# Attention-input transposes for blocks 1 to 4 moved from the tensor engine to a DRAM spread plus vector-engine block transposes, with related scheduling changes on all engines

A Trainium2 kernel in raw Bass, reviewed for correctness before it was run.

## The reference

~~~python
import numpy as np
import jax
import jax.numpy as jnp
def _softmax(x, axis=-1):
    return jax.nn.softmax(x, axis=axis)
def _gelu(x):
    return jax.nn.gelu(x, approximate=True)
def _silu(x):
    return jax.nn.silu(x)
def _sigmoid(x):
    return jax.nn.sigmoid(x)
def _layernorm(x, axis=-1, eps=1e-05):
    m = jnp.mean(x, axis=axis, keepdims=True)
    v = jnp.var(x, axis=axis, keepdims=True)
    return (x - m) / jnp.sqrt(v + eps)
def _scatter_add(tgt, idx, src, axis=0):
    return tgt.at[idx].add(src)
def _segment_sum(src, seg, n):
    return jax.ops.segment_sum(src, seg, n)
kernel_name = 'mk_macaron_d1_jaxref_r4_5633aa'
def setup_inputs(seed: int=0):
    np.random.seed(seed)
    _w = jnp.asarray
    def _L0_attn_setup():
        import math
        import jax, jax.numpy as jnp
        import numpy as np
        EMB = 256
        HEADS = 16
        HEAD_DIM = EMB // HEADS
        def _srms_norm(x, eps=1e-12):
            dtype = x.dtype
            xf = x.astype(jnp.float32)
            scale = 1.0 / math.sqrt(x.shape[-1])
            n = jnp.linalg.norm(xf * scale, axis=-1, keepdims=True)
            return (xf / jnp.maximum(n, eps)).astype(dtype)
        key = jax.random.key(seed)
        ks = jax.random.split(key, 6)
        b, l = (4, 1024)
        x = jax.random.normal(ks[0], (b, l, EMB), dtype=jnp.float32)
        std = math.sqrt(2.0 / (EMB + EMB))
        Wq = jax.random.normal(ks[1], (EMB, EMB), dtype=jnp.float32) * std
        Wk = jax.random.normal(ks[2], (EMB, EMB), dtype=jnp.float32) * std
        Wv = jax.random.normal(ks[3], (EMB, EMB), dtype=jnp.float32) * std
        Wu = jax.random.normal(ks[4], (EMB, EMB), dtype=jnp.float32) * std
        Wo = jax.random.normal(ks[5], (EMB, EMB), dtype=jnp.float32) * std
        return {'x': x, 'Wq': Wq, 'Wk': Wk, 'Wv': Wv, 'Wu': Wu, 'Wo': Wo}
    _L0_attn_in = _L0_attn_setup()
    def _L0_ffn_setup():
        import jax, jax.numpy as jnp
        import numpy as np
        DIM = 256
        def _reference_tuple_inner(x, W_r, W_k, W_v, mu_r, mu_k):
            B, T, C = x.shape
            x_prev = jnp.concatenate([jnp.zeros((B, 1, C), x.dtype), x[:, :-1, :]], axis=1)
            xr = mu_r * x + (1.0 - mu_r) * x_prev
            xk = mu_k * x + (1.0 - mu_k) * x_prev
            r = jax.nn.sigmoid(jnp.einsum('btc,dc->btd', xr, W_r))
            k = jnp.einsum('btc,dc->btd', xk, W_k)
            k_act = jnp.square(jax.nn.relu(k))
            out = r * jnp.einsum('btc,dc->btd', k_act, W_v)
            new_state = x[:, -1, :]
            return (out, new_state)
        key = jax.random.key(seed)
        ks = jax.random.split(key, 6)
        B, T, C = (8, 512, DIM)
        x = jax.random.normal(ks[0], (B, T, C), dtype=jnp.float32)
        s = 1.0 / np.sqrt(C)
        W_r = jax.random.uniform(ks[1], (C, C), jnp.float32, -s, s)
        W_k = jax.random.uniform(ks[2], (C, C), jnp.float32, -s, s)
        W_v = jax.random.uniform(ks[3], (C, C), jnp.float32, -s, s)
        mu_r = jax.random.uniform(ks[4], (C,), jnp.float32)
        mu_k = jax.random.uniform(ks[5], (C,), jnp.float32)
        return {'x': x, 'W_r': W_r, 'W_k': W_k, 'W_v': W_v, 'mu_r': mu_r, 'mu_k': mu_k}
    _L0_ffn_in = _L0_ffn_setup()
    _d = {'L0_attn_x': _L0_attn_in['x'], 'L0_attn_Wq': _L0_attn_in['Wq'], 'L0_attn_Wk': _L0_attn_in['Wk'], 'L0_attn_Wv': _L0_attn_in['Wv'], 'L0_attn_Wu': _L0_attn_in['Wu'], 'L0_attn_Wo': _L0_attn_in['Wo'], 'L0_ffn_W_r': _L0_ffn_in['W_r'], 'L0_ffn_W_k': _L0_ffn_in['W_k'], 'L0_ffn_W_v': _L0_ffn_in['W_v'], 'L0_ffn_mu_r': _L0_ffn_in['mu_r'], 'L0_ffn_mu_k': _L0_ffn_in['mu_k']}
    _x0 = _d['L0_attn_x']
    _d['L0_attn_x'] = jax.random.normal(jax.random.fold_in(jax.random.key(seed), 1), (2, 2048, 256), dtype=_x0.dtype)
    del _x0
    return _d
def reference(L0_attn_x, L0_attn_Wq, L0_attn_Wk, L0_attn_Wv, L0_attn_Wu, L0_attn_Wo, L0_ffn_W_r, L0_ffn_W_k, L0_ffn_W_v, L0_ffn_mu_r, L0_ffn_mu_k):
    def _L0_attn_ref(x, Wq, Wk, Wv, Wu, Wo):
        import math
        import jax, jax.numpy as jnp
        import numpy as np
        EMB = 256
        HEADS = 16
        HEAD_DIM = EMB // HEADS
        def _srms_norm(x, eps=1e-12):
            dtype = x.dtype
            xf = x.astype(jnp.float32)
            scale = 1.0 / math.sqrt(x.shape[-1])
            n = jnp.linalg.norm(xf * scale, axis=-1, keepdims=True)
            return (xf / jnp.maximum(n, eps)).astype(dtype)
        b, l, d = x.shape
        h, hd = (HEADS, HEAD_DIM)
        scale = math.sqrt(hd)
        def proj(W):
            return jnp.einsum('bld,ed->ble', x, W).reshape(b, l, h, hd).transpose(0, 2, 1, 3)
        q = jax.nn.relu(proj(Wq)) / scale
        k = jax.nn.relu(proj(Wk)) / scale
        v = proj(Wv)
        u = jax.nn.silu(proj(Wu))
        kv = jnp.einsum('bhlk,bhlv->bhkv', k, v)
        out = jnp.einsum('bhlk,bhkv->bhlv', q, kv)
        out = _srms_norm(out) * u
        out = out.transpose(0, 2, 1, 3).reshape(b, l, d)
        return jnp.einsum('bld,ed->ble', out, Wo)
    def _L0_ffn_ref(x, W_r, W_k, W_v, mu_r, mu_k):
        import jax, jax.numpy as jnp
        import numpy as np
        DIM = 256
        def _reference_tuple_inner(x, W_r, W_k, W_v, mu_r, mu_k):
            B, T, C = x.shape
            x_prev = jnp.concatenate([jnp.zeros((B, 1, C), x.dtype), x[:, :-1, :]], axis=1)
            xr = mu_r * x + (1.0 - mu_r) * x_prev
            xk = mu_k * x + (1.0 - mu_k) * x_prev
            r = jax.nn.sigmoid(jnp.einsum('btc,dc->btd', xr, W_r))
            k = jnp.einsum('btc,dc->btd', xk, W_k)
            k_act = jnp.square(jax.nn.relu(k))
            out = r * jnp.einsum('btc,dc->btd', k_act, W_v)
            new_state = x[:, -1, :]
            return (out, new_state)
        return _reference_tuple_inner(x, W_r, W_k, W_v, mu_r, mu_k)[0]
    x = L0_attn_x
    x = x + 0.5 * _L0_ffn_ref(_layernorm(x, axis=-1), L0_ffn_W_r, L0_ffn_W_k, L0_ffn_W_v, L0_ffn_mu_r, L0_ffn_mu_k)
    x = x + _L0_attn_ref(_layernorm(x, axis=-1), L0_attn_Wq, L0_attn_Wk, L0_attn_Wv, L0_attn_Wu, L0_attn_Wo)
    x = x + 0.5 * _L0_ffn_ref(_layernorm(x, axis=-1), L0_ffn_W_r, L0_ffn_W_k, L0_ffn_W_v, L0_ffn_mu_r, L0_ffn_mu_k)
    return x
_drawn_inputs = setup_inputs
def setup_inputs(seed=0):
    import zlib
    import numpy as np
    out = dict(_drawn_inputs(seed))
    spreads = {}
    factors = {'L0_ffn_W_r': 3.453, 'L0_ffn_mu_r': 7.118}
    for name, (base, spread) in spreads.items():
        noise = np.random.default_rng([zlib.crc32(name.encode()), seed]).standard_normal(out[name].shape)
        drawn = base * np.exp(spread * noise) if base else spread * noise
        out[name] = jnp.asarray(drawn.astype(out[name].dtype))
    for name, factor in factors.items():
        out[name] = (out[name] * factor).astype(out[name].dtype)
    return out
~~~

## The kernel before

This version passed the check below.

Parts that the change does not touch are left out, as marked.

~~~python
from contextlib import ExitStack
import concourse.bass as bass
from concourse import mybir
F32 = mybir.dt.float32
F32R = mybir.dt.float32r
I32 = mybir.dt.int32
ALU = mybir.AluOpType
ACT = mybir.ActivationFunctionType
AX_X = mybir.AxisListType.X
P = 128
D = 256
HALVES = D // P
HEAD = 16
HEADS = D // HEAD
TILES = 4
BLOCK = TILES * P
ROW = TILES * D
BANK = 512
LN_EPS = 1e-5
NORM_EPS = 1e-12
RSQRT_MAGIC = 0x5F3759DF
STEP_SCALE = 0.375 ** 0.2
CUBIC_B = -2.2515998
CUBIC_C = 2.281366
HELD = 5
PAD = 48
FFN_W = ("ffn_k", "ffn_r", "ffn_v")
ATT_W = ("k", "u", "q")
SUMMED = ATT_W + ("v",)
FFN = [(1, b) for b in range(8)] + [(2, b) for b in range(8)]
def macaron(nc, x, w_t, mu_r, mu_k, out):
    tokens = x.shape[0]
    batches, seq = 2, tokens // 2
    NB = tokens // BLOCK
    BB = seq // BLOCK
    assert x.shape[1] == D and NB == 8 and BB == 4
    with ExitStack() as ctx:
        def sb(name, shape, dt=F32):
            return ctx.enter_context(nc.sbuf_tensor(name, shape, dt))
        def sem(name):
            return ctx.enter_context(nc.semaphore(name))
# ... lines 42 to 108 left out
        psK = ctx.enter_context(nc.psum_tensor("psK", [P, 2, BANK], F32))
        psRV = ctx.enter_context(nc.psum_tensor("psRV", [P, 2, BANK], F32))
        psA = ctx.enter_context(nc.psum_tensor("psA", [P, 2, BANK], F32))
        psX = ctx.enter_context(nc.psum_tensor("psX", [P, 2, BANK], F32))
# ... lines 113 to 130 left out
        s_ffn_lo = [sem(f"s_ffn_lo_{name}") for name in FFN_W]
        s_att_hi = sem("s_att_hi")
        s_att_lo = sem("s_att_lo")
        s_bnA = sem("s_bnA")
        s_aggA = sem("s_aggA")
        s_mvA = sem("s_mvA")
        s_lnA = sem("s_lnA")
        s_xn = sem("s_xn")
        s_xn0 = sem("s_xn0")
        s_tA = sem("s_tA")
        s_spread = [sem(f"s_spread_{g}") for g in range(2)]
        s_quads = [sem(f"s_quads_{g}") for g in range(2)]
        s_prev = sem("s_prev")
        s_mix = sem("s_mix")
        s_halo = sem("s_halo")
        s_hi_k = sem("s_hi_k")
        s_hi_r = sem("s_hi_r")
        s_lo_k = sem("s_lo_k")
        s_lo_r = sem("s_lo_r")
        s_k = sem("s_k")
        s_relu = sem("s_relu")
        s_act_hi = sem("s_act_hi")
        s_sq = sem("s_sq")
        s_act = sem("s_act")
        s_act_lo = sem("s_act_lo")
# ... lines 156 to 205 left out
        NEWTON_OPS = 8
        LAST = len(FFN) - 1
        FROM_PSUM = 13
        SHARED = 12
        def lows(n):
            return 2 * n - (n >= SHARED)
        def psum_squares(n):
            return 2 * (n - NB + 1) - (n >= SHARED)
        def row(tile, block, start=0, n=ROW):
            return tile[:, block * ROW + start:block * ROW + start + n]
        def tile_row(tile, block, t):
            return row(tile, block, t * D, D)
        def q_half(a, m):
# ... lines 219 to 227 left out
        def normalized(n, t):
# ... lines 229 to 231 left out
            return (s_xn0 if vector else s_xn), tiles.index((n, t)) + 1
        def parts(n):
            return 2 * (n - 1)
        def mix_of(n, rk, h):
            if n == 0 and rk == 1:
                return gout[:].rearrange("p t d -> p (t d)")[:, h * BLOCK:(h + 1) * BLOCK]
            return mix[:, rk, h, :]
        def prev_part(n, rk, h):
            return mix_part(n, rk, h) + n
        TURNED = range(3, 7)
        QUAD = 32
        QUADS = P // QUAD
        quads = squares[:].rearrange("p g e -> p (g e)")
        spread = nc.dram_tensor("spread", [len(TURNED), 2, QUADS, P, P], F32).ap()
        def half(g):
            return slice(g * D, (g + 1) * D)
        def first_rows(g, h):
            return (psA, psRV)[g][:, h, 0:D]
        def gate_of(n):
            if n > NB and n % 2:
                return k_tok[:].rearrange("p (g t) d -> p g (t d)", g=2)
            return gate[:]
        APART = (13, 14)
        def value_of(n):
            return psX if n in APART else psRV
        def last_of(t):
            return (psA, psK)[t % 2][:, t // 2, 0:D]
        def first_r_bank(g):
            return (psX, psRV)[g][:, 1, :]
        def mean_of(name):
# ... lines 262 to 266 left out
            return psX[:, 0, half * D:(half + 1) * D]
        def by_head(ap):
            return ap.rearrange("p (g e) -> p g e", e=HEAD)
        def norm_half(engine, g):
# ... lines 271 to 280 left out
        def _(sp):
# ... lines 282 to 285 left out
            def store_x(b):
                sp.wait_ge(s_x3, 2 * (b + 1))
                sp.dma_start(out[b * BLOCK:(b + 1) * BLOCK, :].rearrange("(t p) d -> p t d", p=P),
                             row(xs, b).rearrange("p (t d) -> p t d", t=TILES)).then_inc(s_out, 16)
            for t in (0, 2):
                sp.dma_start(tile_row(xs, 0, t), x[t * P:(t + 1) * P, :]).then_inc(s_x0[t], 16)
            sp.dma_start(raw_ffn[:, 0, :, :], weight_rows("ffn_k")).then_inc(s_w_in["ffn_k"], 16)
            load_x(1)
            sp.dma_start(raw_ffn[:, 1, :, :], weight_rows("ffn_r")).then_inc(s_w_in["ffn_r"], 16)
            sp.dma_start(raw_att[:, 0, :, :], weight_rows("k")).then_inc(s_w_in["k"], 16)
            sp.dma_start(raw_att[:, 1, :, :], weight_rows("u")).then_inc(s_w_in["u"], 16)
            sp.dma_start(raw_ffn_v[:], weight_rows("ffn_v")).then_inc(s_w_in["ffn_v"], 16)
            sp.dma_start(raw_att[:, 2, :, :], weight_rows("q")).then_inc(s_w_in["q"], 16)
            sp.dma_start(wv[:], weight_rows("v")).then_inc(s_w_in["v"], 16)
            load_x(2)
            sp.dma_start(wo[:], weight_rows("o")).then_inc(s_w_in["o"], 16)
            for b in range(3, NB):
                load_x(b)
            for k, n in enumerate(TURNED):
                for g in range(2):
                    sp.wait_ge(*normalized(n, 2 * g + 1))
                    sp.dma_start(spread[k, g].rearrange("j p (q f) -> p q j f", f=QUAD),
                                 xn[:, 2 * g:2 * g + 2, :].rearrange("p t (h j f) -> p (t h) j f", h=HALVES, j=QUADS)
                                 ).then_inc(s_spread[g], 16)
                if k > 0:
                    sp.wait_ge(s_tA, 2 * n)
                for g in range(2):
                    sp.wait_ge(s_spread[g], 16 * (k + 1))
                    sp.dma_start(quads[:, g * BANK:(g + 1) * BANK],
                                 spread[k, g].rearrange("j (c i) e -> (j c) (i e)", i=QUADS)).then_inc(s_quads[g], 16)
            for b in range(NB - 1):
                store_x(b)
            for t in range(TILES):
                sp.wait_ge((s_x3_even, s_x3_odd)[t % 2], t // 2 + 1)
                sp.dma_start(out[(NB - 1) * BLOCK + t * P:(NB - 1) * BLOCK + (t + 1) * P, :],
                             tile_row(xs, NB - 1, t)).then_inc(s_out, 16)
            sp.wait_ge(s_out, 16 * (NB - 1 + TILES))
        @block.gpsimd
        def _(pool):
            nc.gpsimd.memset(ident[:], 0.0).then_inc(s_const, 1)
# ... lines 326 to 360 left out
            def k_low(n):
                for h in range(HALVES):
                    pool.wait_ge(s_hi_k, parts(n) + h + 1)
                    nc.gpsimd.tensor_tensor(mix_k_lo[:, h, :], mix[:, 0, h, :], mix_k_hi[:, h, :].bitcast(F32),
                                            ALU.subtract).then_inc(s_lo_k, 1)
            def r_low(n, halves=range(HALVES)):
                for h in halves:
                    pool.wait_ge(s_hi_r, parts(n) + h + 1)
                    nc.gpsimd.tensor_tensor(mix_r_lo[:, h, :], mix[:, 1, h, :], mix_r_hi[:, h, :].bitcast(F32),
                                            ALU.subtract).then_inc(s_lo_r, 1)
            def act_squares(n):
                for h in range(HALVES):
                    pool.wait_ge(s_act_hi, parts(n) + h + 1)
                    nc.gpsimd.tensor_tensor(act_k[:, h, :], act_k[:, h, :], act_k[:, h, :],
                                            ALU.mult).then_inc(s_sq, 1)
            def act_low(n, squares=True):
                if squares:
                    act_squares(n)
                for h in range(HALVES):
                    pool.wait_ge(s_sq, parts(n) + h + 1)
                    nc.gpsimd.tensor_tensor(act_lo[:, h, :], act_k[:, h, :], act_hi[:, h, :].bitcast(F32),
                                            ALU.subtract).then_inc(s_act_lo, 1)
            def weights_low(which):
                for i in which:
                    pool.wait_ge(s_att_hi, i + 1)
                    nc.gpsimd.tensor_tensor(att_lo[:, :, i, :], raw_att[:, i, :, :],
                                            att_hi[:, :, i, :].bitcast(F32),
                                            ALU.subtract).then_inc(s_att_lo, 1)
            def weight_sum(name):
                pool.wait_ge(s_w_in[name], 16)
                w = wv[:] if name == "v" else raw_att[:, ATT_W.index(name)]
                nc.gpsimd.tensor_tensor(wsum[:, SUMMED.index(name), :], w[:, 0, :], w[:, 1, :],
                                        ALU.add).then_inc(s_wsum, 1)
            def x1_low(a):
                for g in range(2):
                    pool.wait_ge(s_x1hi, a)
                    nc.gpsimd.tensor_tensor(x1_lo[:, g * BANK:(g + 1) * BANK], row(xs, a, g * BANK, BANK),
                                            x1_hi[:, g * BANK:(g + 1) * BANK].bitcast(F32),
                                            ALU.subtract).then_inc(s_x1lo, 1)
            def kt_low(a):
                for g in range(2):
                    pool.wait_ge(s_kt_hi, 2 * (a - 1) + g + 1)
                    tiles = slice(2 * g, 2 * g + 2)
                    nc.gpsimd.tensor_tensor(k_lo[:, tiles, :], k_tok[:, tiles, :], k_hi[:, tiles, :].bitcast(F32),
                                            ALU.subtract).then_inc(s_kt_lo, 1)
            def norm_second(j):
                pool.wait_ge(s_rn, j + 1)
                pool.wait_ge(s_gu, 2 * j + 2)
                norm_half(nc.gpsimd, 1).then_inc(s_gn1, 1)
            def act_low_12():
                pool.wait_ge(s_act_12, 1)
                nc.gpsimd.tensor_tensor(act_lo[:, 1, :], act_k[:, 1, :], act_hi[:, 1, :].bitcast(F32),
                                        ALU.subtract).then_inc(s_act_lo_12, 1)
            def act_low2(n):
                for h in range(HALVES):
                    pool.wait_ge(s_act, 2 * (n - NB) + h + 1)
                    nc.gpsimd.tensor_tensor(act_lo[:, h, :], act_k[:, h, :], act_hi[:, h, :].bitcast(F32),
                                            ALU.subtract).then_inc(s_act_lo, 1)
            def add_ffn2(n):
                b = FFN[n][1]
# ... lines 421 to 424 left out
            def ffn_weight_low(i):
                pool.wait_ge(s_ffn_hi, i + 1)
                nc.gpsimd.tensor_tensor(ffn_lo[:, i, :, :], raw_of(i), ffn_hi[:, i, :, :].bitcast(F32),
                                        ALU.subtract).then_inc(s_ffn_lo[i], 1)
            for g in range(2):
                pool.wait_ge(s_aggA, 2 * g + 2)
# ... lines 431 to 444 left out
            r_low(1, (0,))
            scales_a(2)
            weights_low((0,))
            pool.wait_ge(*normalized(2, 2))
            weights_low((1, 2))
            scales_b(0)
            for i in range(1, 6):
                act_low(i)
                scales_a(i + 2)
                k_low(i + 1)
                if i > 1:
                    kt_low(i - 1)
                scales_b(i)
                x1_low(i)
                if i == 1:
                    weight_sum("v")
                if i == 2:
                    pool.wait_ge(s_wo_hi, 1)
                    nc.gpsimd.tensor_tensor(wo_lo[:], wo[:], wo_hi[:].bitcast(F32), ALU.subtract).then_inc(s_wo_lo, 1)
            norm_second(0)
            act_low(6)
            k_low(7)
            kt_low(5)
            scales_b(6)
            x1_low(6)
            scales_a(8)
            norm_second(1)
            act_low(7)
            kt_low(6)
            scales_b(7)
            x1_low(7)
# ... lines 476 to 495 left out
            scales_a(15)
            pool.wait_ge(s_lo_k, parts(15))
            r_low(14)
            add_ffn2(12)
            add_ffn2(13)
            pool.wait_ge(s_lo_r, 2 * (len(FFN) - 1))
            add_ffn2(14)
            for t in (0, 2):
# ... lines 504 to 507 left out
        def _(act):
            for t in (1, 3):
                act.dma_start(tile_row(xs, 0, t), x[t * P:(t + 1) * P, :]).then_inc(s_x0[t], 16)
            for rk, given in enumerate((mu_k, mu_r)):
                act.dma_start(mu_rows[rk:rk + 1, :], given.rearrange("p h -> (p h)").unsqueeze(0)).then_inc(s_mu_in, 16)
            def ffn_weight_high(i):
                act.wait_ge(s_w_in[FFN_W[i]], 16)
                nc.scalar.activation(ffn_hi[:, i, :, :], raw_of(i), ACT.Identity).then_inc(s_ffn_hi, 1)
            def att_weight_high(i):
                act.wait_ge(s_wcen, i + 1)
                nc.scalar.activation(att_hi[:, :, i, :], raw_att[:, i, :, :],
                                     ACT.Identity).then_inc(s_att_hi, 1)
            def normalize(n, tiles=range(TILES)):
                b = FFN[n][1]
                act.wait_ge(s_lnA, 3 * n)
                if n > 0:
                    act.wait_ge(s_tA, 2 * n)
                for t in tiles:
                    if t in xn_vector.get(n, ()):
                        continue
                    nc.scalar.activation(xn[:, t, :], tile_row(xs, b, t), ACT.Identity,
                                         bias=shiftA[:, t:t + 1], scale=rstdA[:, t:t + 1]).then_inc(s_xn, 1)
            def first_column(n):
                stage, b = FFN[n]
                act.wait_ge(s_halo, n + 1)
                if n == 0:
                    for rk, m in enumerate((mix[:, 0, :, 0], gout[:].rearrange("p (h t) d -> p h (t d)", h=HALVES)[:, :, 0])):
                        nc.scalar.activation(m, halo[:, 0, rk, :], ACT.Copy).then_inc(s_prev0, 1)
                    return
                nc.scalar.activation(mix[:, :, :, 0], halo[:, 0 if b % BB == 0 else stage, :, :],
                                     ACT.Copy).then_inc(s_prev, 1)
            def previous_part(n, rk, h):
                act.wait_ge(s_tA, 2 * n + h + 1)
# ... lines 541 to 549 left out
            def previous(n, halves=range(HALVES)):
                if n == 1:
                    act.wait_ge(s_k, 2)
                else:
                    act.wait_ge(s_lo_k, parts(n))
                    act.wait_ge(s_lo_r, parts(n))
                if 0 in halves:
                    first_column(n)
# ... lines 558 to 560 left out
            def mix_high(n, rk, halves=range(HALVES)):
# ... lines 562 to 564 left out
                for h in halves:
                    act.wait_ge(s_mix, mix_part(n, rk, h))
                    nc.scalar.activation(hi[:, h, :], mix[:, rk, h, :], ACT.Identity).then_inc(done, 1)
            def activate_k(n, halves=range(HALVES)):
                for h in halves:
                    act.wait_ge(s_k, 2 * n + h + 1)
                    if n == 1 and h == 0:
                        act.wait_ge(s_v, 2)
                    elif n > 0 and h == 0:
                        act.wait_ge(s_act_lo, lows(n - 1))
                    nc.scalar.activation(act_k[:, h, :], psK[:, h, :], ACT.Relu).then_inc(s_relu, 1)
                    act.wait_ge(s_relu, 2 * n + h + 1)
                    if n == 0:
                        nc.scalar.activation(act_k[:, h, :], act_k[:, h, :], ACT.Square).then_inc(s_act_first, 1)
                        continue
                    if n > 1 and h == 0:
                        act.wait_ge(s_v, 2 * n)
                    nc.scalar.activation(act_hi[:, h, :], act_k[:, h, :], ACT.Square).then_inc(s_act_hi, 1)
            def activate_k2(n):
                for h in range(HALVES):
                    act.wait_ge(s_k, 2 * n + h + 1)
                    if h == 0:
                        act.wait_ge(s_act_lo, lows(n - 1))
                        act.wait_ge(s_v, 2 * n)
                    nc.scalar.activation(act_k[:, h, :], psK[:, h, :], ACT.Relu).then_inc(s_relu, 1)
                    act.wait_ge(s_relu, 2 * n + h + 1)
                    nc.scalar.activation(act_hi[:, h, :], act_k[:, h, :], ACT.Square).then_inc(s_act_hi, 1)
                    if n < SHARED or (n == SHARED and h == 1):
                        act.wait_ge(s_act_hi, parts(n) + h + 1)
                        nc.scalar.activation(act_k[:, h, :], act_k[:, h, :], ACT.Square
                                             ).then_inc(s_act if n < SHARED else s_act_12, 1)
            def sigmoid_r(n, g):
                act.wait_ge(s_r, 2 * n + g + 1)
                if n > 0 and g == 0 and n != NB + 1:
                    act.wait_ge(*added(n - 2 if n > NB else n - 1))
                rows = first_r_bank(g) if n == 0 else psRV[:, g, :]
                nc.scalar.activation(gate_of(n)[:, g, :], rows, ACT.Sigmoid).then_inc(s_gate, 1)
            def x2_high(a):
                for h in range(HALVES):
                    act.wait_ge(s_tB, 2 * a + h + 1)
                    if a > 0 and h == 0:
                        act.wait_ge(s_q, 2 * a)
                    nc.scalar.activation(x2_hi[:, h, :], psX[:, h, :], ACT.Identity).then_inc(s_x2hi, 1)
            def x1_high(a):
                act.wait_ge(s_x1, 2 * (a + 1))
                act.wait_ge(s_gt, a)
                nc.scalar.activation(x1_hi[:], row(xs, a), ACT.Identity).then_inc(s_x1hi, 1)
            def kt_high(a, g):
                act.wait_ge(s_kt, 4 * a + 2 * g + 2)
                tiles = slice(2 * g, 2 * g + 2)
                nc.scalar.activation(k_hi[:, tiles, :], k_tok[:, tiles, :], ACT.Identity).then_inc(s_kt_hi, 1)
            def sigmoid_u(a, t):
                act.wait_ge(s_ku, 4 * a + t + 1)
# ... lines 618 to 630 left out
            def relu_q(a):
                for m in range(HALVES):
                    act.wait_ge(s_q, 2 * a + m + 1)
                    nc.scalar.activation(q_half(a, m), psX[:, m, :], ACT.Relu).then_inc(s_relu_q, 1)
            def square_heads(j):
                ps = psA if j < BB else psK
# ... lines 637 to 642 left out
            def keep_g_rows(j):
                for h in range(HALVES):
                    act.wait_ge(s_tg, 2 * j + h + 1)
                    if j > 0 and h == 0:
                        act.wait_ge(s_wo, 2 * j)
                    nc.scalar.activation(g_hi[:, h, :], psX[:, h, :], ACT.Identity).then_inc(s_g, 1)
            act.wait_ge(s_zero, 1)
            nc.scalar.activation(warm[:], warm[:], ACT.Sigmoid)
# ... lines 651 to 661 left out
            mix_high(1, 0, (0,))
            sigmoid_r(0, 1)
            mix_high(1, 0, (1,))
            mix_high(1, 1)
            att_weight_high(0)
            att_weight_high(1)
            att_weight_high(2)
            ffn_weight_high(2)
            normalize(2)
            def front(i, nxt, a):
                if i == 1:
                    x2_high(a)
                activate_k(i)
                if a is not None and i > 1:
                    x2_high(a)
                if nxt is not None:
                    previous(nxt)
                sigmoid_r(i, 0)
                if nxt is not None:
                    mix_high(nxt, 0)
            for i in range(1, 7):
                front(i, i + 1, i - 1)
                sigmoid_u(i - 1, 0)
                sigmoid_r(i, 1)
                sigmoid_u(i - 1, 1)
                if i > 1:
                    kt_high(i - 1, 0)
                sigmoid_u(i - 1, 2)
                sigmoid_u(i - 1, 3)
                if i > 1:
                    kt_high(i - 1, 1)
                if i == 6:
                    keep_g_rows(0)
                mix_high(i + 1, 1)
                if i <= 5:
                    normalize(i + 2)
                if i >= 5:
                    square_heads(i - 5)
                x1_high(i)
                if i == 2:
                    act.wait_ge(s_w_in["o"], 16)
                    nc.scalar.activation(wo_hi[:], wo[:], ACT.Identity).then_inc(s_wo_hi, 1)
                relu_q(i - 1)
            front(7, None, 6)
            normalize(8)
            sigmoid_u(6, 0)
            sigmoid_r(7, 1)
            sigmoid_u(6, 1)
            kt_high(6, 0)
            sigmoid_u(6, 2)
            sigmoid_u(6, 3)
            kt_high(6, 1)
            keep_g_rows(1)
            square_heads(2)
            relu_q(6)
# ... lines 717 to 770 left out
        def _(dve):
            nc.vector.memset(warm[:], 0.0).then_inc(s_zero, 1)
            nc.vector.memset(halo[:], 0.0).then_inc(s_halo, 1)
            def ffn_weight_low(i):
                dve.wait_ge(s_ffn_hi, i + 1)
                nc.vector.tensor_tensor(ffn_lo[:, i, :, :], raw_of(i), ffn_hi[:, i, :, :].bitcast(F32),
                                        ALU.subtract).then_inc(s_ffn_lo[i], 1)
            def center_weight(name, means):
                dve.wait_ge(s_wmean, means)
                w = wv[:] if name == "v" else raw_att[:, ATT_W.index(name)]
                nc.vector.tensor_tensor(w, w, mean_of(name).unsqueeze(1).to_broadcast([P, HALVES, D]),
                                        ALU.subtract).then_inc(s_wcen, 1)
            def bn_rows(n, tiles):
                stage, b = FFN[n]
                if n > 0 and 0 in tiles:
# ... lines 786 to 790 left out
                for t in tiles:
                    if n == 0:
                        dve.wait_ge(s_x0[t], 16)
                    nc.vector.bn_stats(statsA[:, t, :], tile_row(xs, b, t)).then_inc(s_bnA, 1)
            def bn_all(n, tiles=range(TILES)):
                if n > 0:
                    if n > 1:
# ... lines 798 to 800 left out
                for t in tiles:
                    dve.wait_ge(s_bnA, 4 * n + t + 1)
                    nc.vector.bn_aggr(meanvarA[:, t, :], statsA[:, t, :]).then_inc(s_aggA, 1)
            def stats_a(n):
                bn_rows(n, range(TILES))
                bn_all(n)
            def stats_b(a):
                dve.wait_ge(s_x1, 2 * (a + 1))
                if a > 0:
                    dve.wait_ge(s_mvB, a)
                for t in range(TILES):
                    nc.vector.bn_stats(statsB[:, t, :], tile_row(xs, a, t)).then_inc(s_bnB, 1)
                for t in range(TILES):
                    dve.wait_ge(s_bnB, 4 * a + t + 1)
# ... lines 815 to 820 left out
            def turn(n, free=()):
                for s, v in free:
                    dve.wait_ge(s, v)
                dve.wait_ge(s_halo, n + 1)
                blocks = quads.rearrange("p (g i t h f) -> p g h t i f", g=2, i=QUADS, t=2, h=HALVES)
                for g in range(2):
                    dve.wait_ge(s_quads[g], 16 * (n - TURNED[0] + 1))
                    for h in range(HALVES):
                        last = nc.vector.transpose(
                            psA[:, h, half(g)].rearrange("p (t c i) -> p t i c", t=2, i=QUADS), blocks[:, g, h, :, :, :])
                        if g == 1:
                            last.then_inc(s_tA, 1)
            def mix_first(rk, g, h):
                dve.wait_ge(s_prev0, first_part(rk, g, h) + 2)
                m = mix_of(0, rk, h)[:, half(g)]
                nc.vector.scalar_tensor_tensor(out=m, in0=first_rows(g, h), scalar=mu[:, rk, h:h + 1], in1=m,
                                               op0=ALU.mult, op1=ALU.add).then_inc(s_mix0, 1)
            def next_column(n):
                last_rows = psRV[:, :, D - 1] if n == 0 else psA[:, :, BLOCK - 1]
                nc.vector.tensor_tensor(halo[:, FFN[n][0], :, :], one_mu[:],
                                        last_rows.unsqueeze(1).to_broadcast([P, 2, HALVES]),
                                        ALU.mult).then_inc(s_halo, 1)
            def mix_current(n, halves=range(HALVES)):
                for h in halves:
                    for rk in range(2):
# ... lines 846 to 848 left out
            def r_low(n, halves=range(HALVES)):
                for h in halves:
                    dve.wait_ge(s_hi_r, parts(n) + h + 1)
                    nc.vector.tensor_tensor(mix_r_lo[:, h, :], mix[:, 1, h, :], mix_r_hi[:, h, :].bitcast(F32),
                                            ALU.subtract).then_inc(s_lo_r, 1)
            def k_low(n):
                dve.wait_ge(s_lo_k, parts(n))
                for h in range(HALVES):
                    dve.wait_ge(s_hi_k, parts(n) + h + 1)
                    nc.vector.tensor_tensor(mix_k_lo[:, h, :], mix[:, 0, h, :], mix_k_hi[:, h, :].bitcast(F32),
                                            ALU.subtract).then_inc(s_lo_k, 1)
            def mix_k_first(n):
                for rk, h in ((0, 0), (1, 0), (0, 1)):
# ... lines 862 to 865 left out
            def act_low2(n, halves=range(HALVES)):
                for h in halves:
                    dve.wait_ge(s_act_hi, parts(n) + h + 1)
                    nc.vector.scalar_tensor_tensor(out=psK[:, h, :], in0=psK[:, h, :], scalar=0.0, in1=act_k[:, h, :],
                                                   op0=ALU.max, op1=ALU.mult).then_inc(s_act, 1)
                    dve.wait_ge(s_act, psum_squares(n - 1) + h + 1)
                    nc.vector.tensor_tensor(act_lo[:, h, :], psK[:, h, :], act_hi[:, h, :].bitcast(F32),
                                            ALU.subtract).then_inc(s_act_lo, 1)
            def gate_ffn(n, g):
                if n in APART:
# ... lines 876 to 879 left out
            def add_ffn1(n, g):
                b = FFN[n][1]
                dve.wait_ge(s_gated, 2 * n + g + 1)
                xb = row(xs, b, g * BANK, BANK)
                nc.vector.tensor_tensor(xb, xb, gate_of(n)[:, g, :], ALU.add).then_inc(s_x1, 1)
            def x2_low(a):
                for h in range(HALVES):
                    dve.wait_ge(s_x2hi, 2 * a + h + 1)
                    nc.vector.tensor_tensor(x2_lo[:, h, :], psX[:, h, :], x2_hi[:, h, :].bitcast(F32),
                                            ALU.subtract).then_inc(s_x2lo, 1)
# ... lines 890 to 976 left out
            def normalize_some(n, tiles=range(TILES)):
# ... lines 978 to 980 left out
                for t in tiles:
# ... lines 982 to 985 left out
                    nc.vector.tensor_scalar(xn[:, t, :], tile_row(xs, FFN[n][1], t), meanvarA[:, t, 0:1],
                                            rstdA[:, t:t + 1], ALU.subtract, ALU.mult).then_inc(s_xn0, 1)
            for tiles in ((0, 1), (2, 3)):
                bn_rows(0, tiles)
# ... lines 990 to 1010 left out
            mix_current(1)
            center_weight("q", 3)
            stats_a(2)
            gate_ffn(0, 0)
            gate_ffn(0, 1)
            add_ffn1(0, 0)
            add_ffn1(0, 1)
            normalize_some(2)
            r_low(1, (1,))
            x2_low(0)
            stats_b(0)
            ffn_weight_low(2)
            def projections(a):
                for t in range(TILES):
                    silu(a, t)
            for i in range(1, 7):
                if 1 < i <= 5:
                    stats_a(i + 2)
                    turn(i + 1, {4: [(s_wcen, 4)], 5: [(s_kvbd, 1)]}.get(i, ()))
                if i > 1:
                    x2_low(i - 1)
                mix_current(i + 1)
                if i == 1:
                    stats_a(3)
                projections(i - 1)
                if i == 6:
                    g_low(0)
                gate_ffn(i, 0)
                add_ffn1(i, 0)
                gate_ffn(i, 1)
                add_ffn1(i, 1)
                if i == 6:
                    add_attention(0)
                stats_b(i)
                r_low(i + 1)
                if i == 3:
                    center_weight("v", 4)
                keep_g(i - 1)
                if i == 4:
                    mask_kv(0)
                if i == 6:
                    stats_a(8)
                if i >= 5:
                    gate_heads(i - 5)
                    head_norms(i - 5)
            x2_low(6)
            projections(6)
            g_low(1)
            for g in range(2):
                gate_ffn(7, g)
# ... lines 1061 to 1120 left out
        def _(pe):
# ... lines 1122 to 1198 left out
            def ffn_v(n):
                if n == LAST:
                    pe.wait_ge(s_halo, n + 2)
                for t, c in v_steps(n):
# ... lines 1203 to 1209 left out
                    if n == 0:
                        if t == 0:
                            pe.wait_ge(s_act_first, c + 1)
                        last = nc.tensor.matmul(dst, act_k[:, c, tok(t)], raw_ffn_v[:, c, :],
                                                start=(c == 0), stop=(c == HALVES - 1))
# ... lines 1215 to 1227 left out
            def transpose_b(a):
                for h in range(HALVES):
                    if a > 0:
                        pe.wait_ge(s_relu_q, 2 * a - 1 + h)
                    for t in range(TILES):
                        if h == 0 and t % 2 == 0:
                            pe.wait_ge(s_x1, 2 * a + t // 2 + 1)
                        last = nc.tensor.transpose(psX[:, h, tok(t)], row(xs, a, t * D + h * P, P), ident[:])
                    last.then_inc(s_tB, 1)
            def k_and_u(a):
                for t in range(TILES):
                    if t == 2:
                        pe.wait_ge(s_relu, 2 * min(a + 2, NB))
                        if a == NB - 1:
                            pe.wait_ge(s_gacc, a)
                    for c in range(HALVES):
                        if t == 0:
                            pe.wait_ge(s_x2hi, 2 * a + HALVES)
                            pe.wait_ge(s_x2lo, 2 * a + HALVES)
                        ku = slice(0, 2)
                        last = product((psX, psK)[t // 2][:, t % 2, :].rearrange("p (n e) -> p n e", n=2),
                                       x2_hi[:, c, tok(t)], x2_lo[:, c, tok(t)],
                                       att_hi[:, c, ku, :], att_lo[:, c, ku, :], c == 0, c == HALVES - 1)
                    last.then_inc(s_ku, 1)
            def gram(a):
                pe.wait_ge(s_silu, 4 * a + 3)
                if a > 0:
                    pe.wait_ge(s_x1lo, 2 * a)
                for f in range(HALVES):
                    for t in range(TILES):
                        dst = psK[:, 0, f * D:(f + 1) * D]
# ... lines 1259 to 1287 left out
            def attend(j, free):
# ... lines 1289 to 1291 left out
                pe.wait_ge(s_kvbd, j // BB + 1)
                pe.wait_ge(s_relu_q, 2 * (j + 1))
                for t in range(TILES):
                    for h in range(HALVES):
# ... lines 1296 to 1359 left out
            transpose_b(0)
            transpose_a(2)
            pe.wait_ge(s_ffn_lo[1], 1)
            ffn_r(1)
            pe.wait_ge(s_att_lo, 3)
            k_and_u(0)
            pe.wait_ge(s_ffn_lo[2], 1)
            ffn_v(1)
            gram(0)
            q_of(0, (s_silu, 2))
            for i in range(2, 5):
                ffn_k(i, [(s_gacc, i - 1)])
                transpose_b(i - 1)
                ffn_r(i)
                k_and_u(i - 1)
                ffn_v(i)
                if i == 3:
                    weight_mean("v")
                gram(i - 1)
                q_of(i - 1, (s_silu, 4 * (i - 1) + 2))
            kv(0, [(s_halo, 7)])
            ffn_k(5, [(s_gacc, 4)])
            transpose_b(4)
            ffn_r(5)
            k_and_u(4)
            ffn_v(5)
            gram(4)
            attend(0, [(s_halo, 8)])
            q_of(4, (s_silu, 18))
            ffn_k(6, [(s_gacc, 5)])
            transpose_a(7, [(s_gu, 2)])
            transpose_b(5)
            ffn_r(6)
            k_and_u(5)
            transpose_g(0, [(s_silu, 22)])
# ... lines 1395 to 1446 left out
_W = {"ffn_k": "L0_ffn_W_k", "ffn_r": "L0_ffn_W_r", "ffn_v": "L0_ffn_W_v", "k": "L0_attn_Wk",
      "v": "L0_attn_Wv", "u": "L0_attn_Wu", "q": "L0_attn_Wq", "o": "L0_attn_Wo"}
def kernel(**inputs):
# ... lines 1450 to 1459 left out
    def dram(name):
        return nc.dram_tensor(name, arrays[name].shape, F32, kind="ExternalInput").ap()
    out = nc.dram_tensor("out_dram", arrays["x_dram"].shape, F32, kind="ExternalOutput").ap()
# ... lines 1463 to 1467 left out
~~~

## The change

The change frees the tensor engine of `transpose_b` for blocks 1 to 4. SP spreads the updated `xs` rows through DRAM into `gout`, which is idle in those rounds, and `turn_x` transposes 32×32 blocks from there into `psX`. ACT now writes the normalized rows directly in the spread order, so the existing spread DMA moves longer runs. Statistics, the `wo` split, one square of round 1 and the waits of `k_and_u` are rearranged so that each engine starts its next work earlier.

~~~diff
--- before.py
+++ after.py
@@ -139,8 +139,10 @@
         s_xn0 = sem("s_xn0")
         s_tA = sem("s_tA")
         s_spread = [sem(f"s_spread_{g}") for g in range(2)]
         s_quads = [sem(f"s_quads_{g}") for g in range(2)]
+        s_spread_x = [sem(f"s_spread_x_{g}") for g in range(2)]
+        s_quads_x = [sem(f"s_quads_x_{g}") for g in range(2)]
         s_prev = sem("s_prev")
         s_mix = sem("s_mix")
         s_halo = sem("s_halo")
         s_hi_k = sem("s_hi_k")
@@ -242,8 +244,14 @@
         QUAD = 32
         QUADS = P // QUAD
         quads = squares[:].rearrange("p g e -> p (g e)")
         spread = nc.dram_tensor("spread", [len(TURNED), 2, QUADS, P, P], F32).ap()
+        TURNED_X = range(1, 5)
+        quads_x = gout[:].rearrange("p t d -> p (t d)")
+        spread_x = nc.dram_tensor("spread_x", [len(TURNED_X), 2, QUADS, P, P], F32).ap()
+        def spread_rows(t):
+            return xn[:].rearrange("p t d -> p (t d)").rearrange("p (g j t h f) -> p g t h j f", g=2, j=QUADS, t=2, h=HALVES
+                                                                 )[:, t // 2, t % 2, :, :, :]
         def half(g):
             return slice(g * D, (g + 1) * D)
         def first_rows(g, h):
             return (psA, psRV)[g][:, h, 0:D]
@@ -300,17 +308,25 @@
             load_x(2)
             sp.dma_start(wo[:], weight_rows("o")).then_inc(s_w_in["o"], 16)
             for b in range(3, NB):
                 load_x(b)
-            for k, n in enumerate(TURNED):
+            for k, (n, a) in enumerate(zip(TURNED, TURNED_X)):
                 for g in range(2):
+                    sp.wait_ge(s_x1, 2 * a + g + 1)
+                    sp.dma_start(spread_x[k, g].rearrange("j p (q f) -> p q j f", f=QUAD),
+                                 row(xs, a, g * BANK, BANK).rearrange("p (q j f) -> p q j f", j=QUADS, f=QUAD)
+                                 ).then_inc(s_spread_x[g], 16)
                     sp.wait_ge(*normalized(n, 2 * g + 1))
-                    sp.dma_start(spread[k, g].rearrange("j p (q f) -> p q j f", f=QUAD),
-                                 xn[:, 2 * g:2 * g + 2, :].rearrange("p t (h j f) -> p (t h) j f", h=HALVES, j=QUADS)
+                    sp.dma_start(spread[k, g].rearrange("j p e -> p j e"),
+                                 xn[:, 2 * g:2 * g + 2, :].rearrange("p t d -> p (t d)").rearrange("p (j e) -> p j e", j=QUADS)
                                  ).then_inc(s_spread[g], 16)
                 if k > 0:
+                    sp.wait_ge(s_tB, 2 * a)
                     sp.wait_ge(s_tA, 2 * n)
                 for g in range(2):
+                    sp.wait_ge(s_spread_x[g], 16 * (k + 1))
+                    sp.dma_start(quads_x[:, g * BANK:(g + 1) * BANK],
+                                 spread_x[k, g].rearrange("j (c i) e -> (j c) (i e)", i=QUADS)).then_inc(s_quads_x[g], 16)
                     sp.wait_ge(s_spread[g], 16 * (k + 1))
                     sp.dma_start(quads[:, g * BANK:(g + 1) * BANK],
                                  spread[k, g].rearrange("j (c i) e -> (j c) (i e)", i=QUADS)).then_inc(s_quads[g], 16)
             for b in range(NB - 1):
@@ -369,16 +385,21 @@
                     nc.gpsimd.tensor_tensor(mix_r_lo[:, h, :], mix[:, 1, h, :], mix_r_hi[:, h, :].bitcast(F32),
                                             ALU.subtract).then_inc(s_lo_r, 1)
             def act_squares(n):
                 for h in range(HALVES):
+                    if (n, h) == (1, 1):
+                        continue
                     pool.wait_ge(s_act_hi, parts(n) + h + 1)
                     nc.gpsimd.tensor_tensor(act_k[:, h, :], act_k[:, h, :], act_k[:, h, :],
                                             ALU.mult).then_inc(s_sq, 1)
             def act_low(n, squares=True):
                 if squares:
                     act_squares(n)
                 for h in range(HALVES):
-                    pool.wait_ge(s_sq, parts(n) + h + 1)
+                    if (n, h) == (1, 1):
+                        pool.wait_ge(s_act_first, HALVES + 1)
+                    else:
+                        pool.wait_ge(s_sq, parts(n) + h + 1 - (n > 1))
                     nc.gpsimd.tensor_tensor(act_lo[:, h, :], act_k[:, h, :], act_hi[:, h, :].bitcast(F32),
                                             ALU.subtract).then_inc(s_act_lo, 1)
             def weights_low(which):
                 for i in which:
@@ -453,15 +474,15 @@
                 scales_a(i + 2)
                 k_low(i + 1)
                 if i > 1:
                     kt_low(i - 1)
+                if i == 2:
+                    pool.wait_ge(s_wo_hi, 1)
+                    nc.gpsimd.tensor_tensor(wo_lo[:], wo[:], wo_hi[:].bitcast(F32), ALU.subtract).then_inc(s_wo_lo, 1)
                 scales_b(i)
                 x1_low(i)
                 if i == 1:
                     weight_sum("v")
-                if i == 2:
-                    pool.wait_ge(s_wo_hi, 1)
-                    nc.gpsimd.tensor_tensor(wo_lo[:], wo[:], wo_hi[:].bitcast(F32), ALU.subtract).then_inc(s_wo_lo, 1)
             norm_second(0)
             act_low(6)
             k_low(7)
             kt_low(5)
@@ -524,9 +545,12 @@
                     act.wait_ge(s_tA, 2 * n)
                 for t in tiles:
                     if t in xn_vector.get(n, ()):
                         continue
-                    nc.scalar.activation(xn[:, t, :], tile_row(xs, b, t), ACT.Identity,
+                    given, rows = tile_row(xs, b, t), xn[:, t, :]
+                    if n in TURNED:
+                        given, rows = given.rearrange("p (h j f) -> p h j f", h=HALVES, j=QUADS), spread_rows(t)
+                    nc.scalar.activation(rows, given, ACT.Identity,
                                          bias=shiftA[:, t:t + 1], scale=rstdA[:, t:t + 1]).then_inc(s_xn, 1)
             def first_column(n):
                 stage, b = FFN[n]
                 act.wait_ge(s_halo, n + 1)
@@ -579,8 +603,11 @@
                         continue
                     if n > 1 and h == 0:
                         act.wait_ge(s_v, 2 * n)
                     nc.scalar.activation(act_hi[:, h, :], act_k[:, h, :], ACT.Square).then_inc(s_act_hi, 1)
+                    if (n, h) == (1, 1):
+                        act.wait_ge(s_act_hi, HALVES)
+                        nc.scalar.activation(act_k[:, h, :], act_k[:, h, :], ACT.Square).then_inc(s_act_first, 1)
             def activate_k2(n):
                 for h in range(HALVES):
                     act.wait_ge(s_k, 2 * n + h + 1)
                     if h == 0:
@@ -670,10 +697,15 @@
             normalize(2)
             def front(i, nxt, a):
                 if i == 1:
                     x2_high(a)
-                activate_k(i)
-                if a is not None and i > 1:
+                if a in TURNED_X:
+                    activate_k(i, (0,))
+                    x2_high(a)
+                    activate_k(i, (1,))
+                else:
+                    activate_k(i)
+                if i > 5:
                     x2_high(a)
                 if nxt is not None:
                     previous(nxt)
                 sigmoid_r(i, 0)
@@ -696,12 +728,12 @@
                 if i <= 5:
                     normalize(i + 2)
                 if i >= 5:
                     square_heads(i - 5)
-                x1_high(i)
                 if i == 2:
                     act.wait_ge(s_w_in["o"], 16)
                     nc.scalar.activation(wo_hi[:], wo[:], ACT.Identity).then_inc(s_wo_hi, 1)
+                x1_high(i)
                 relu_q(i - 1)
             front(7, None, 6)
             normalize(8)
             sigmoid_u(6, 0)
@@ -829,8 +861,18 @@
                         last = nc.vector.transpose(
                             psA[:, h, half(g)].rearrange("p (t c i) -> p t i c", t=2, i=QUADS), blocks[:, g, h, :, :, :])
                         if g == 1:
                             last.then_inc(s_tA, 1)
+            def turn_x(a):
+                dve.wait_ge(s_relu_q, 2 * a)
+                blocks = quads_x.rearrange("p (g i t h f) -> p g h t i f", g=2, i=QUADS, t=2, h=HALVES)
+                for g in range(2):
+                    dve.wait_ge(s_quads_x[g], 16 * (a - TURNED_X[0] + 1))
+                    for h in range(HALVES):
+                        last = nc.vector.transpose(
+                            psX[:, h, half(g)].rearrange("p (t c i) -> p t i c", t=2, i=QUADS), blocks[:, g, h, :, :, :])
+                        if g == 1:
+                            last.then_inc(s_tB, 1)
             def mix_first(rk, g, h):
                 dve.wait_ge(s_prev0, first_part(rk, g, h) + 2)
                 m = mix_of(0, rk, h)[:, half(g)]
                 nc.vector.scalar_tensor_tensor(out=m, in0=first_rows(g, h), scalar=mu[:, rk, h:h + 1], in1=m,
@@ -1019,21 +1061,26 @@
             r_low(1, (1,))
             x2_low(0)
             stats_b(0)
             ffn_weight_low(2)
-            def projections(a):
+            def projections(a, n=None):
                 for t in range(TILES):
+                    if n is not None:
+                        bn_rows(n, (t,))
                     silu(a, t)
             for i in range(1, 7):
+                if i == 2:
+                    stats_a(4)
                 if 1 < i <= 5:
-                    stats_a(i + 2)
                     turn(i + 1, {4: [(s_wcen, 4)], 5: [(s_kvbd, 1)]}.get(i, ()))
+                if i - 1 in TURNED_X:
+                    turn_x(i - 1)
                 if i > 1:
                     x2_low(i - 1)
                 mix_current(i + 1)
                 if i == 1:
                     stats_a(3)
-                projections(i - 1)
+                projections(i - 1, i + 3 if 2 <= i <= 4 else None)
                 if i == 6:
                     g_low(0)
                 gate_ffn(i, 0)
                 add_ffn1(i, 0)
@@ -1041,12 +1088,14 @@
                 add_ffn1(i, 1)
                 if i == 6:
                     add_attention(0)
                 stats_b(i)
+                if 2 <= i <= 4:
+                    bn_all(i + 3)
+                keep_g(i - 1)
                 r_low(i + 1)
                 if i == 3:
                     center_weight("v", 4)
-                keep_g(i - 1)
                 if i == 4:
                     mask_kv(0)
                 if i == 6:
                     stats_a(8)
@@ -1241,10 +1290,10 @@
                         if a == NB - 1:
                             pe.wait_ge(s_gacc, a)
                     for c in range(HALVES):
                         if t == 0:
-                            pe.wait_ge(s_x2hi, 2 * a + HALVES)
-                            pe.wait_ge(s_x2lo, 2 * a + HALVES)
+                            pe.wait_ge(s_x2hi, 2 * a + c + 1)
+                            pe.wait_ge(s_x2lo, 2 * a + c + 1)
                         ku = slice(0, 2)
                         last = product((psX, psK)[t // 2][:, t % 2, :].rearrange("p (n e) -> p n e", n=2),
                                        x2_hi[:, c, tok(t)], x2_lo[:, c, tok(t)],
                                        att_hi[:, c, ku, :], att_lo[:, c, ku, :], c == 0, c == HALVES - 1)
@@ -1368,9 +1417,8 @@
             gram(0)
             q_of(0, (s_silu, 2))
             for i in range(2, 5):
                 ffn_k(i, [(s_gacc, i - 1)])
-                transpose_b(i - 1)
                 ffn_r(i)
                 k_and_u(i - 1)
                 ffn_v(i)
                 if i == 3:
@@ -1378,9 +1426,8 @@
                 gram(i - 1)
                 q_of(i - 1, (s_silu, 4 * (i - 1) + 2))
             kv(0, [(s_halo, 7)])
             ffn_k(5, [(s_gacc, 4)])
-            transpose_b(4)
             ffn_r(5)
             k_and_u(4)
             ffn_v(5)
             gram(4)
~~~

## The check

The check is the build for the chip, then a run in the instruction-level simulator with its race detector on. The run must end, and the outputs must be finite and agree with the reference within bounds. The ways it can end:

A. it passes
B. a data race: two accesses to the same memory (SBUF, PSUM or DRAM) that nothing orders, a PSUM bank conflict among them
C. a semaphore race: a wait that different increments can meet, or an increment or clear that is not ordered with a wait and can change what the wait sees
D. deadlock or hang: instructions wait on each other for ever, whether the build finds the cycle, the simulator stops, or the run times out
E. NaN or inf turns up in an output or on the way
F. wrong values: finite, but they differ from the reference by more than the check allows
G. a read of memory that was never written or still holds another tile's data, or an access out of bounds
H. the build refuses the kernel: no space, an operand or instruction that the hardware rules do not allow, or a check of the builder such as low-precision accumulation
I. the chip stops the program with an error

## The review, before the run

**`quads_x` on `gout` (least trusted place).**
- The first fill (k=0) has no `s_tB` wait. It follows `s_spread_x`, which follows `s_x1 >= 3`. `add_ffn1(1, 0)` comes after `s_gated`, hence after the PE's value product of round 1, which is later in PE order than the round 0 r product that read `gout`.
- Refills wait `s_tB >= 2 * a`. For a=2 that is 4: two from `transpose_b(0)` and two from `turn_x(1)`. The previous reader is done.
- `gout` next serves attention. `attend(0, [(s_halo, 8)])` needs `mix_current(6)`, which follows `turn_x(4)` on DVE. `gate_heads(0)` is later on DVE too.

**`psX`.**
- `turn_x(a)` waits `s_relu_q >= 2 * a`, so the last read of `q_of(a-1)`'s output is over.
- `s_tB` rises once per half at g=1, after both token halves of that bank.
- ACT then reads bank h, and DVE reads it after `s_x2hi`.
- `k_and_u` at t=0, c=0 now starts after half 0 only. It writes bank 0, whose readers `x2_high` and `x2_low` for h=0 are both waited for. Bank 1 is written at t=1, after the c=1 wait. The PSUM page forbids two engines in one bank and quadrant at once; here they are in different banks.
- PE overwrites DVE's data with a group that starts at c=0.

**Ordering lost with `transpose_b`.** PE no longer waits `s_x1 >= 2i` before `ffn_r(i)`, which reuses `psRV`. `ffn_k(i, [(s_gacc, i - 1)])` still covers this: `keep_g(i-2)` runs in DVE round i-1 after both `gate_ffn(i-1, g)`.

**Semaphores.**
- `s_tB` has increments from PE (a=0), DVE (1–4), then PE. They are ordered: `turn_x(1)` needs `relu_q(0)`, and `transpose_b(5)` needs `relu_q(4)`, which follows `s_tB >= 10`.
- `s_sq` gives one in round 1, then two per round. The wait `parts(n) + h + 1 - (n > 1)` is 2 and 3 for n=2, which matches.
- `s_act_first` reaches 3 only after ACT's `s_v >= 2`, so PE's round 0 waits are past.
- Spread and quad semaphores are per g, and each trip is consumed before the next DMA on the same semaphore.

**Deadlock.**
- SP trip k uses products of round k+1, and DVE and ACT consume the result in round k+2.
- ACT's `x2_high(a)` between the two `activate_k` halves needs `turn_x(a)`. That needs only round i-1 work: `relu_q(i-2)` and the quads.
- `bn_all(i + 3)` needs Pool's `scales_a(i + 2)`, which follows `act_low(i)`; nothing there needs later DVE work.
- Pool's `wo_lo` needs `wo_hi`, which follows `normalize(4)`. `scales_a(4)` is earlier in the same Pool round.
- `keep_g` before `r_low`: `gram(i-1)` needs `kt_low(i-1)` and `x1_low(i-1)`, neither of which needs `r_low(i+1)`.

**Layouts.**
- `spread_rows(t)` stores (g j t h f). Half g is 512 contiguous elements viewed as (j e) with e=(t h f), the order the old DMA produced. Tiles 2g and 2g+1 stay inside half g, so the g=0 DMA does not touch what ACT is writing.
- `spread_x` uses q=(t h) on `xs`, giving the same block form. Output columns are t·128 + 4c + i, and partitions are feature j·32 + f in half h, equal to the old `psX` layout.
- `gout` is P × 1024, enough for both halves.

**Hardware rules.** DVE writes four-byte data to PSUM, as the PSUM page requires. The ACT write has three free dimensions, as many as the existing DVE transposes. The DMAs do not cast if `gout` is fp32 like the other default buffers.

**Statistics.** `bn_rows(n, (t,))` takes its guard at tile 0, which is called first. The guard lines of `bn_all` are not shown. They are parametrized by n, and running earlier should only lengthen the wait; a guard that leaned on `keep_g` order would be a race.

**Numerics.** Transposes copy fp32; the extra square is the same function on ACT.

Chances: A 86, B 5, C 1, D 3, E 0, F 2, G 1, H 2, I 0.
Forecast: A

## The result

The version passed the check. It also gave the right result on a Trainium2 chip.

## Which parts matter

Each of these was run through the same check:

- the change without its part at lines 373 to 457 (from `pool.wait_ge(s_act_hi, parts(n) + h + 1)`) of the kernel before: failed with a data race ("RaceCondition: Single-core race (core 0) / READ(act_k) without proper synchronization with prior op WRITE(act_k) which is Activation instruction #44, but this READ is only synchronized with Activation instructions through #43. / Prior Instruction I-789 : ACT Activation wait:S[s_act_hi]>=2 out=[dt.float32@act_k_set+512:[[1024, 128], [1, 512]]] in=[dt.float32@act_k_set+512:[[1024, 128], [1, 512]], 0, 1, 0] func=ActivationFunctionType.Square  update:S[s_act_first]++1")
- the change without its part at lines 461 to 675 (from `if i == 2:`) of the kernel before: deadlocked ("DeadlockException: Deadlock detected! / simulate(): machine quiescent with 46 timeline(s) still parked — deadlock: /   core 0 I-1896: parked on SemWait { wait: SyncWait { sync_type: semaphore, id: 173, ant_name: Some("s_v"), wait_mode: sem_ge_imm, wait_value: Some(3), wait_reg: None }, receive_overhead_ns: 7 }")

## Why

**The square moved from Pool to ACT (both runs with a part left out land here).**
- In round 1, ACT writes `act_hi[:, 1, :]` from `act_k[:, 1, :]`. It then waits `act.wait_ge(s_act_hi, HALVES)` and squares `act_k[:, 1, :]` in place, incrementing `s_act_first`.
- Round 0 gives that semaphore 2 increments, so this one makes 3. Pool's `pool.wait_ge(s_act_first, HALVES + 1)` waits for exactly 3, which orders its read of both `act_k` and `act_hi`.
- `act_squares` skips `(1, 1)`, so the half is squared once.
- `s_sq` therefore holds 1 after round 1 and 3 after round 2. The waits with `- (n > 1)` ask for 1, then 2 and 3.

Without the first part, Pool keeps its own square behind `s_act_hi` of 2 while ACT still squares in place. The reported race is a READ of `act_k` ordered only through ACT instruction #43 against #44, the Square that updates `s_act_first`. That fits, though the message does not name the reading engine. That part also holds the early `wo_lo`, about which the race says nothing.

Without the second part, the ACT square is missing but Pool's wait for 3 remains.
- Waiter: Pool in `act_low(1)`, h=1, in trip i=1.
- Missing increment: ACT's `activate_k(1)`, h=1, in `front(1, 2, 0)`. ACT passes it without raising `s_act_first` past 2.
- So `act_lo[:, 1, :]` is never written. `ffn_v(1)` cannot finish, which fits the printed wait for `s_v` of 3.

That part also drops the row order, the new `front` and the deletion of the late `wo_lo`. The deadlock says nothing about those.

**`gout` as landing buffer.** Before each refill SP waits `sp.wait_ge(s_tB, 2 * a)`. For a=2 that is 4: two from `transpose_b(0)` and two from `turn_x(1)`. `turn_x` increments only in its g=1 pass, so both halves have been read. That wait is a second guard: the same trip's `sp.wait_ge(s_x1, 2 * a + g + 1)` follows `add_ffn1(a, g)`, which DVE reaches after `turn_x(a - 1)` and after `x2_low(a - 1)`, whose wait on `s_x2hi` follows `s_tB` through ACT.

**`psX`.** `turn_x(a)` waits `dve.wait_ge(s_relu_q, 2 * a)`, so ACT has emptied both banks of `q_of(a-1)`. In `k_and_u`, t=0 writes bank 0 after only the h=0 waits, and bank 0's two readers are exactly those. Bank 1 is written at t=1, after the c=1 waits. Had t=0 written bank 1, the split wait would have been too short (not run).

**Row layout.** `spread_rows(t)` stores (g j t h f). Half g holds tiles 2g and 2g+1 alone, so `normalized(n, 2 * g + 1)` is enough for each DMA. With g placed inside j, the g=0 DMA would cover bytes ACT is still writing (not run).

**No cycle through SP.** Trip k waits for `add_ffn1(k + 1, g)`, `normalize(k + 3)` and, for k > 0, `turn_x(k)` and `turn(k + 2)`, all of round k+1. The data are consumed in round k+2. ACT's `x2_high(a)` between the two halves of `activate_k` needs `turn_x(a)`. DVE reaches that call without the second half.

**PE without `transpose_b`.** The lost `s_x1` wait is covered by `ffn_k(i, [(s_gacc, i - 1)])`, if `keep_g` raises `s_gacc` as its place suggests; its body is left out.

**Not settled.** The `gout`, `psX`, layout and statistics arguments rest on printed lines and the pass. No run removed one of them alone. The guards inside `bn_rows` and `bn_all` are left out.

## On a chip

The version also gave the right result on a Trainium2 chip, so that question is answered for the run made there. The order of DMA completions is one thing to check by reading as well. The Trainium skill's page "DMA: Bandwidth & Descriptors" says a DMA that reads what an earlier one wrote must wait for its full completion count, and the code does so with `sp.wait_ge(s_spread_x[g], 16 * (k + 1))`.

## The review in hindsight

The forecast was right. The steps that carried it were the count of `s_tB` for the refill ("For a=2 that is 4"), the two-bank argument for `k_and_u`, and the placing of SP's trip k between rounds k+1 and k+2.

One real gap remains. The review put least trust in `gout` and treated the moved square, apart from its numerics, only through counts: "`s_act_first` reaches 3 only after ACT's `s_v >= 2`, so PE's round 0 waits are past." That shows the reused semaphore does not disturb its old waiter. It does not show what orders Pool's read of `act_k[:, 1, :]` after ACT's in-place write. The first run with a part left out failed at that pairing, and the deadlock of the second fits it. The closing lines were visible: the `continue` in `act_squares`, ACT's wait on `s_act_hi`, and Pool's wait for `HALVES + 1`. Naming the three together would have closed it.

## What to carry to other kernels

When one piece of work moves from one engine to another, check three edits together: the old engine must skip it, the new engine must signal it to a consumer that waits for that signal, and every later count on the old semaphore must account for the missing increment. Leaving out the old engine's side, with the early `wo_lo`, gave a race on the shared buffer here, and leaving out the new engine's side, with other edits, gave a deadlock. When a semaphore is reused for the handover, check the new waiter's data as well as the old waiter's count.
